# A change to a kernel

A Trainium2 kernel in raw Bass. Each change is traced through the code before it is run; then its result is given, and at the end why.

## The inputs

The reference program's inputs, by name, type and shape:

~~~text
L0_attn_x: float32 [4, 2048, 256]
L0_attn_c_attn_w: float32 [768, 256]
L0_attn_c_attn_b: float32 [768]
L0_attn_q2l_w: float32 [32, 16]
L0_attn_q2l_b: float32 [32]
L0_attn_kv2l_w: float32 [32, 16]
L0_attn_kv2l_b: float32 [32]
L0_attn_l2o_w: float32 [16, 32]
L0_attn_l2o_b: float32 [16]
L0_attn_wqk_w: float32 [32, 32]
L0_attn_wqk_b: float32 [32]
L0_attn_cproj_w: float32 [256, 256]
L0_attn_cproj_b: float32 [256]
L0_ffn_rw1: float32 [256, 1024]
L0_ffn_rb1: float32 [1024]
L0_ffn_rw2: float32 [1024, 8]
L0_ffn_rb2: float32 [8]
L0_ffn_ew1: float32 [8, 256, 1024]
L0_ffn_eb1: float32 [8, 1024]
L0_ffn_ew2: float32 [8, 1024, 256]
L0_ffn_eb2: float32 [8, 256]
~~~

## The kernel

This version passes the check below. Parts that the changes do not touch are left out, as marked.

~~~python
import itertools
from contextlib import ExitStack
import numpy as np
import concourse.bass as bass
from concourse import mybir
F32 = mybir.dt.float32
F32R = mybir.dt.float32r
BF16 = mybir.dt.bfloat16
U32 = mybir.dt.uint32
ALU = mybir.AluOpType
ACT = mybir.ActivationFunctionType
AX = mybir.AxisListType
P = 128
B, T, C = 4, 2048, 256
N = B * T
H, HD, L = 16, 16, 32
HG = P // L
G = H // HG
CH = 512
NC = T // CH
TT = CH // P
KC = C // P
SLOTS = B * G
SCALE = float(L) ** -0.5
E, CAP, HID = 8, 1024, 1024
# ... lines 26 to 34 stand in the diff
        self.nc, self.ctx, self.stage, self.side = nc, ctx, stage, side
    def sb(self, name, shape, dt=F32):
        return self.ctx.enter_context(self.nc.sbuf_tensor(f"{self.stage}_{name}", shape, dt, side=self.side))
    def ps(self, name, shape, dt=F32):
        return self.ctx.enter_context(self.nc.psum_tensor(f"{self.stage}_{name}_bank", shape, dt))
    def sem(self, name):
        return self.ctx.enter_context(self.nc.semaphore(f"{self.stage}_{name}"))
class Carried:
    def __init__(self, nc, ctx):
# ... lines 44 to 47 left out
        self.consts_in = s.sem("consts_in")
        self.rows_in = [s.sem(f"rows_in{i}") for i in range(2)]
        self.sums_in = [s.sem(f"sums_in{i}") for i in range(2)]
        self.recip_done = s.sem("recip_done")
# ... lines 52 to 58 stand in the diff
    def open_rows(self, nc, ctx):
        s = Scope(nc, ctx, "kept", side="right")
# ... lines 61 to 64 left out
        self.rw1 = s.sb("rw1", [P, KC, HID])
# ... lines 66 to 79 left out
def load_sums(sp, d, chunks, sums, done):
    rows = slice(chunks.start * H, chunks.stop * H)
# ... lines 82 to 97 left out
    UNITS = B * NC * G
# ... lines 99 to 104 left out
        sb, ps, sem = s.sb, s.ps, s.sem
# ... lines 106 to 138 left out
        raw = parts[:, 1].bitcast(F32)
        cq = raw[0:64, 0:2].rearrange("p f n -> p (f n)").rearrange("p (g c) -> p g c", g=G)
        ck = raw[0:64, 2:4].rearrange("p f n -> p (f n)").rearrange("p (g c) -> p g c", g=G)
        raw = parts[:, 2].bitcast(F32)
# ... lines 143 to 178 left out
        block = ctx.enter_context(nc.Block())
# ... lines 180 to 471 left out
    tiles, left = [0], list(range(1, TT * c))
# ... lines 473 to 499 left out
    parts, at = [], 0
    for head, tile in bank_of_edges(j, t):
        parts.append((head, tile, at, at + (tile + 1) * P))
        at = parts[-1][3]
# ... lines 504 to 532 left out
        p.before = self
# ... lines 534 to 553 left out
    def unit(self, plan):
        u = plan.u
        start = max(plan.now + OUT_OF_TILES * plan.tiled, max(plan.reduced[0] + SIGNAL, plan.last) + RELOAD)
        p = plan.copy()
        now = start + self.unit_cost[u]
        p.kind, p.now, p.last, p.tiled, p.u = "unit", now, now - self.parts[u][-1] / 2400 - MATMUL, False, u + 1
        drained = now - MATMUL + DRAIN
        if self.diagonal[u]:
            vector = (drained + 0.192 if drained > p.vector else p.vector) + sum(MASKED_MAX[n] for n in self.parts[u])
        else:
            vector = max(p.vector, drained + 0.038) + 0.598
        p.reduced = p.reduced[1:] + (vector + 0.075,)
        vector += self.vector_extra.get(u, 0.0)
        if u in self.rows_after:
            p.rows += ((self.rows_after[u], vector + ROWS_PUT),)
        p.vector = vector
        return p
# ... lines 571 to 605 left out
        p.ready, p.weighed = p.ready[1:], p.weighed[1:] + (p.now + DRAIN,)
# ... lines 607 to 624 left out
        p.ready, p.rows, p.read = (), (), 0.0
        p.before = p.kind = None
        plans = [p]
        for _ in range(NU + NS + NK):
# ... lines 629 to 644 left out
        self.total = plan.now
# ... lines 646 to 662 left out
def attend(nc, a, d, kept, first):
# ... lines 664 to 668 left out
    with ExitStack() as ctx:
        s = Scope(nc, ctx, "att")
        sb, ps, sem = s.sb, s.ps, s.sem
# ... lines 672 to 677 left out
        empty_rows = sb("empty_rows", [P, 8, ROW])
        empty_ids = sb("empty_ids", [P, 8])
# ... lines 680 to 688 left out
        empty_set = sem("empty_set")
# ... lines 690 to 703 left out
        block = ctx.enter_context(nc.Block())
# ... lines 705 to 715 left out
        def _(sp):
# ... lines 717 to 726 left out
            def put_shift(n):
                sp.wait_ge(rows_ready, n + 1)
                for part in range(2):
                    row = q_tile(n)[3 * L + part:3 * L + part + 1].rearrange("w j (t n) -> w (j t) n", n=P)
                    for at in range(0, P, L):
                        rows = slice(at + part * HG * TT, at + (part + 1) * HG * TT)
                        sp.dma_start(row[:, :, at:at + L].bitcast(F32), max_rows[rows, n % 2]).then_inc(shift_in[n % 2], 16)
# ... lines 734 to 737 left out
            def empty(i):
                if i < E:
                    sp.dma_start(disp_rows[i], empty_rows[:].rearrange("p r c -> p (r c)")).then_inc(disp_zeroed, 16)
                else:
                    sp.dma_start(more_rows, empty_rows[:, :, 0:C]).then_inc(disp_zeroed, 16)
            def first_rows():
                for i in range(2):
                    sp.wait_ge(y_out[i], 16 * G * NC // 2)
# ... lines 746 to 752 stand in the diff
            def spread_recips():
# ... lines 754 to 757 left out
            sp.dma_start(empty_ids[:], a["empty_ids"]).then_inc(late_in, 16)
# ... lines 759 to 763 left out
            sp.wait_ge(empty_set, 2)
# ... lines 765 to 857 left out
        def _(act):
            def read_acc(n):
                act.wait_ge(weighted, LAST_STEP[n])
                if n >= 2:
                    act.wait_ge(y_out[n % 2], 16 * (n // 2))
                nc.scalar.activation(y_raw[:, n % 2], acc[:], ACT.Copy).then_inc(acc_read, 1)
            read_next = 0
            for h, (k, j, heads) in enumerate(GROUPS):
                q0 = first_query(k)
                if k >= PROBS and j == 0:
                    act.wait_ge(weighted, k - PROBS + 1)
                act.wait_ge(scored, h + 1)
                nc.scalar.activation(probs[:, k % PROBS, j:j + heads, q0:CH],
                                     score_ps[h % SCOREB][:, 0:heads * (CH - q0)].rearrange("p (j n) -> p j n", j=heads),
                                     ACT.Exp).then_inc(exped, 1)
                while read_next < CHUNKS and h == read_after(read_next):
                    read_acc(read_next)
                    read_next += 1
        @block.gpsimd
        def _(pool):
            nc.gpsimd.memset(k_st[3 * L:3 * L + 2, 0:NC - 1].bitcast(F32), 1.0).then_inc(ones_set, 1)
            pool.wait_ge(ones_set, 1)
# ... lines 880 to 886 stand in the diff
                if k == FIRST_STEP[1]:
                    pool.wait_ge(masked, TT)
                    nc.gpsimd.memset(k_st[3 * L:3 * L + 2, NC - 1:].bitcast(F32), 1.0).then_inc(ones_set, 1)
# ... lines 890 to 894 left out
                pool.sem_inc(kept.due, 1)
# ... lines 896 to 898 left out
            pool.wait_ge(kept.consts_in, 32)
            pool.wait_ge(kept.rows_in[0], 48)
            nc.gpsimd.tensor_tensor(kept.xr[:], kept.xr[:], kept.b_out[:].unsqueeze(1).broadcast_to([P, TT, C]),
                                    ALU.add).then_inc(kept.biased, 1)
        @block.vector
        def _(dve):
            dve.wait_ge(kept.consts_in, 32)
# ... lines 906 to 954 left out
EPS = 1e-5
SUBS = 2
DROPPED = 65536
def mix_and_route(nc, a, d, kept, early):
    NCH = B * NC
    ROUND = 4
    BATCHES = slice(EARLY, EARLY + P // H), slice(EARLY + P // H, NCH)
    with ExitStack() as ctx:
        s = Scope(nc, ctx, "mix")
        sb, ps, sem = s.sb, s.ps, s.sem
        rw1 = kept.rw1
# ... lines 966 to 972 left out
        before = sb("before", [P, P], BF16)
        ones_b = sb("ones_b", [P, P], BF16)
        rev = sb("rev", [P, E])
# ... lines 976 to 978 left out
        sums = [sb(f"sums{i}", [(batch.stop - batch.start) * H, CH]) for i, batch in enumerate(BATCHES)]
# ... lines 980 to 986 stand in the diff
        x1 = sb("x1", [P, ROUND, TT, ROW])
        stats = sb("stats", [P, SUBS, TT, 6])
        moments = sb("moments", [P, SUBS, TT, 2])
        std = sb("std", [P, SUBS, TT])
        rstd = sb("rstd", [P, SUBS, TT])
        shift = sb("shift", [P, SUBS, TT])
# ... lines 993 to 1017 left out
        consts_in = sem("consts_in")
        set_up = sem("set_up")
# ... lines 1020 to 1024 left out
        stats_done = sem("stats_done")
        moments_done = sem("moments_done")
        std_done = sem("std_done")
        rstd_done = sem("rstd_done")
        norm_ready = sem("norm_ready")
# ... lines 1030 to 1050 left out
        block = ctx.enter_context(nc.Block())
# ... lines 1052 to 1058 left out
        z_rows = d["z"][0:N].rearrange("(i p t) c -> i p t c", p=P, t=TT)
# ... lines 1060 to 1071 left out
        def ready(engine, signal, value):
            if value > 0:
                engine.wait_ge(signal, value)
# ... lines 1075 to 1237 left out
        def _(act):
            def deviation(c):
                ready(act, moments_done, count(c, TT, TT))
                nc.scalar.activation(std[:, c[1] % SUBS], moments[:, c[1] % SUBS, :, 1], ACT.Sqrt,
                                     bias=eps[:]).then_inc(std_done, 1)
            def norm(c, tiles):
                sub, buf = c[1] % SUBS, c[1] % ROUND
                ready(act, norm_ready, count(c, 1, 1))
                ready(act, rows_free, count(c, 1, 1 - ROUND))
                ready(act, x1_out[buf], count(c, 16, 0, bufs=ROUND))
                for t in tiles:
                    nc.scalar.activation(x1[:, buf, t, 0:C], z[:, sub, t], ACT.Identity, bias=shift[:, sub, t:t + 1],
                                         scale=rstd[:, sub, t:t + 1]).then_inc(x1_done, 1)
            def step(c):
# ... lines 1252 to 1256 left out
                for m in range(MC):
                    ready(act, hid_ready, count(c, MC, m + 1))
                    nc.scalar.activation(hid[:, m], hid_ps[m % 2][:], ACT.Relu, bias=rb1[:, m:m + 1]).then_inc(hid_done, 1)
                    if m == 4 and ahead:
                        deviation(after(c, 1))
                    if m >= 5 and ahead:
                        norm(after(c, 1), range(m - 5, TT if m == MC - 1 else m - 4))
# ... lines 1264 to 1270 stand in the diff
            deviation((0, 0))
            norm((0, 0), range(TT))
# ... lines 1273 to 1275 left out
        def _(dve):
# ... lines 1277 to 1281 left out
            def scale_y(c):
# ... lines 1283 to 1287 left out
                for k in range(KC):
                    nc.vector.tensor_tensor(yt[:, k], yk[buf][:, k], rk[buf][:, k], ALU.mult).then_inc(y_scaled, 1)
# ... lines 1290 to 1292 left out
            def moments_of(c):
                sub = c[1] % SUBS
                for i in range(2):
                    ready(dve, mixed, count(c, 2, i + 1))
                    ready(dve, biased, count(c, 1, 1))
                    if c[1] >= SUBS:
                        ready(dve, x1_done, count(c, TT, TT - TT * SUBS))
                    x = kept.xr if is_first(c) else xb[:, sub]
                    nc.vector.tensor_tensor(z[:, sub, 2 * i:2 * i + 2], mix_ps[i][:], x[:, 2 * i:2 * i + 2],
                                            ALU.add).then_inc(z_done, 1)
                    if is_first(c) and i == 0:
                        scale_y((0, 1))
                for t in range(TT):
                    if t % 2 == 0:
                        ready(dve, z_done, count(c, 2, t // 2 + 1))
                    nc.vector.bn_stats(stats[:, sub, t], z[:, sub, t]).then_inc(stats_done, 1)
                for t in range(TT):
                    ready(dve, stats_done, count(c, TT, t + 1))
                    dve.sem_inc(kept.due, 1)
                    nc.vector.bn_aggr(moments[:, sub, t], stats[:, sub, t]).then_inc(moments_done, 1)
                ready(dve, std_done, count(c, 1, 1))
                nc.vector.reciprocal(rstd[:, sub], std[:, sub]).then_inc(rstd_done, 1)
                ready(dve, rstd_done, count(c, 1, 1))
                nc.vector.scalar_tensor_tensor(shift[:, sub], moments[:, sub, :, 0], -1.0, rstd[:, sub],
                                               ALU.mult, ALU.mult).then_inc(norm_ready, 1)
# ... lines 1318 to 1349 left out
            def place(c, n):
                v = nc.vector
                sub, ci = c[1] % SUBS, c[0] * ROUND + c[1]
# ... lines 1353 to 1357 left out
                flat = rank[:].rearrange("p k t -> p (k t)")
                n += chained(c, n, [
                    lambda: v.tensor_reduce(pos[:], at_pos[:].rearrange("p k t e -> p (k t) e"), AX.X, ALU.add),
                    lambda: v.tensor_scalar(fits[:], pos[:], float(CAP), None, ALU.is_lt),
                    lambda: v.tensor_scalar(off[:], fits[:], -float(DROPPED), float(DROPPED + E * CAP), ALU.mult, ALU.add),
                    lambda: v.scalar_tensor_tensor(slot[:], flat, -float(CAP), pos[:], ALU.mult, ALU.add)])
# ... lines 1364 to 1370 stand in the diff
            def step(c):
                split_x1(c)
# ... lines 1373 to 1382 left out
            nc.vector.memset(rw2[:, :, E:L], 0.0).then_inc(prepared, 1)
            ready(dve, rw1_split, 1)
            nc.vector.tensor_tensor(rw1_low[:], rw1[:], rw1_high[:].bitcast(F32), ALU.subtract).then_inc(prepared, 1)
# ... lines 1386 to 1391 left out
class ExpertOperands:
    def __init__(self, nc, ctx, a):
# ... lines 1394 to 1396 left out
        self.rev = s.sb("rev", [P, E])
        self.w1 = s.sb("w1", [P, SUBS, KC, HID])
        self.w2 = s.sb("w2", [P, SUBS, MC, C])
# ... lines 1400 to 1402 left out
        self.due = s.sem("due")
# ... lines 1404 to 1412 left out
    def load_first(self, sp):
        sp.dma_start(self.ident[:], self.a["ident"]).then_inc(self.ident_in, 16)
        sp.dma_start(self.rev[:], self.a["rev"]).then_inc(self.ident_in, 16)
# ... lines 1416 to 1436 stand in the diff
        w2_low = sb("w2_low", [P, SUBS, MC, C], F32R)
        rows_high = sb("rows_high", [P, 2, KC, CH], F32R)
        rows_low = sb("rows_low", [P, 2, KC, CH], F32R)
        hid = sb("hid", [P, 2, CH])
        hid_high = sb("hid_high", [P, MC, CH], F32R)
# ... lines 1442 to 1451 stand in the diff
        rows_high_done = sem("rows_high_done")
        turned_copied = sem("turned_copied")
        hid_high_done = sem("hid_high_done")
        hid_ready = sem("hid_ready")
        hid_done = sem("hid_done")
# ... lines 1457 to 1479 stand in the diff
                    sp.wait_ge(weights_split, 2 * (e - SUBS + 1))
# ... lines 1481 to 1503 stand in the diff
            def turn(q):
                pe.wait_ge(rows_in[q % RING], 16 * (q // RING + 1))
# ... lines 1506 to 1511 left out
            def first(q):
                sub = q // 2 % SUBS
                if q % 2 == 0:
                    pe.wait_ge(weights_split, 2 * (q // 2) + 1)
# ... lines 1516 to 1548 left out
        def _(act):
            def high_w1(e):
# ... lines 1551 to 1554 left out
                nc.scalar.activation(w1_high[:, sub], w1[:, sub], ACT.Copy).then_inc(weights_high, 1)
            def high_w2(e):
                nc.scalar.activation(w2_high[:, e % SUBS], w2[:, e % SUBS], ACT.Copy).then_inc(weights_high, 1)
            def rows_of(q):
                for k in range(KC):
                    act.wait_ge(turned, KC * q + k + 1)
# ... lines 1561 to 1566 stand in the diff
            for q in range(HALVES):
                sub = q // 2 % SUBS
                if q % 2 == 0:
                    act.wait_ge(b_in[sub], 32 * (q // 2 // SUBS + 1))
                for m in range(MC):
# ... lines 1572 to 1574 left out
                    nc.scalar.activation(hid_high[:, m], hid_ps[m % 4][:], ACT.Relu, bias=b1[:, sub, m:m + 1])
                    if MC * q + m >= 2:
# ... lines 1577 to 1589 stand in the diff
            def low_weights(e, i):
                w, high, low = layers[i]
                dve.wait_ge(weights_high, 2 * e + i + 1)
                nc.vector.tensor_tensor(low[:, e % SUBS], w[:, e % SUBS], high[:, e % SUBS].bitcast(F32),
                                        ALU.subtract).then_inc(weights_split, 1)
            def rows_of(q):
                for k in range(KC):
# ... lines 1597 to 1619 stand in the diff
                    dve.wait_ge(b_in[sub], 32 * (q // 2 // SUBS + 1))
                for i in range(2):
# ... lines 1622 to 1731 stand in the diff
    angle = np.outer(np.arange(T, dtype=f), inv).astype(f)
    cos = np.tile(np.repeat(np.cos(angle), 2, axis=1).T, (HG, 1)).astype(f)
    sin = np.tile(np.repeat(np.sin(angle), 2, axis=1).T, (HG, 1)).astype(f)
    rot = np.zeros((2, P, P), f)
    even = np.arange(0, P, 2)
# ... lines 1737 to 1746 stand in the diff
        "edge": np.where(np.arange(CH)[None, :] - (CH - P) > row[:, None], NEG, 0.0).astype(f),
    }
def laid_out(w):
# ... lines 1750 to 1754 left out
    bias = w["L0_attn_c_attn_b"]
    return {
# ... lines 1757 to 1763 left out
        "b_small": np.stack([np.tile(w[f"L0_attn_{n}_b"], HG) for n in ("q2l", "kv2l", "wqk")], axis=1),
# ... lines 1765 to 1768 left out
        "l2o_b": np.tile(w["L0_attn_l2o_b"], HG)[:, None],
# ... lines 1770 to 1776 left out
        "eb2": np.tile(w["L0_ffn_eb2"][:, None, :], (1, P, 1)),
    }
def program(nc, a, out):
# ... lines 1780 to 1792 left out
    kept = Carried(nc, kept_ctx)
# ... lines 1794 to 1798 left out
    with ExitStack() as expert_ctx:
# ... lines 1800 to 1807 stand in the diff
    nc = bacc.Bacc("TRN2", target_bir_lowering=False, num_devices=1)
    arrays = {**laid_out({k: np.asarray(v) for k, v in inputs.items()}), **const_arrays()}
# ... lines 1810 to 1816 left out
~~~

## The check

Each version is built for the chip and then run in the instruction-level simulator with its race detector on. The run must end, and the outputs must be finite and agree with the reference within bounds. A version can fail by a data race, a semaphore race, a deadlock, NaN or inf, wrong values, a read of memory that it has not written, or a refusal by the build. The simulator fills memory that was never written with NaN and refuses most reads of bytes that still belong to an earlier tile. The race detector takes semaphore waits and drains, with what follows from them, as order. Queue order serves between TensorE's matmuls and transposes, except in the row-tile case below; on another engine it does not order a compute instruction's write after an earlier compute instruction's read, whatever the distance. It also counts as data races, when nothing orders them, two engines on one PSUM bank and 32-partition quadrant, reads included; two matmuls from different row tiles of one tiling mode into one bank and quadrant; and two Pool instructions in which different Q7 cores both read or both write the same 16 partitions, the cores being counted from each operand's start partition. A wait on an engine's compute instruction covers its earlier compute instructions. Most reads of SBUF or PSUM bytes last written under another tensor's name are refused, padding included.

## Change 1, to the kernel above

~~~diff
--- before.py
+++ after.py
@@ -26,9 +26,9 @@
 MC = HID // P
 NEG = -1.0e30
 LEAST = -3.0e38
-TAGS = 3
+TAGS = 4
 ROW = C + TAGS
-ROW_ID, FIRST, GAP = C, C + 1, C + 2
+ROW_ID, FIRST, GAP = C, C + 2, C + 3
 EARLY = 2
 class Scope:
     def __init__(self, nc, ctx, stage, side="left"):
@@ -52,7 +52,6 @@
         self.recips_out = s.sem("recips_out")
         self.recip_in = [s.sem(f"recip_in{i}") for i in range(2)]
         self.y_out = [s.sem(f"y_out{i}") for i in range(2)]
-        self.rw1_in = s.sem("rw1_in")
         self.due = s.sem("due")
         self.biased = s.sem("biased")
         self.y_scaled = s.sem("y_scaled")
@@ -746,7 +745,7 @@
                 load_sums(sp, d, slice(0, EARLY), kept.sums[:], kept.sums_in[0])
                 load_values(sp, d, 0, kept.yk, kept.rows_in[0])
                 sp.dma_start(kept.xr[:], x_src[0]).then_inc(kept.rows_in[0], 16)
-                sp.dma_start(kept.rw1[:], a["rw1"].rearrange("(k p) n -> p k n", p=P)).then_inc(kept.rw1_in, 16)
+                sp.dma_start(kept.rw1[:], a["rw1"].rearrange("(k p) n -> p k n", p=P)).then_inc(kept.consts_in, 16)
             def first_recips():
                 sp.wait_ge(kept.recip_done, 1)
                 store_recips(sp, d, slice(0, EARLY), kept.sums[:], kept.recips_out)
@@ -880,7 +879,7 @@
             nc.gpsimd.memset(empty_rows[:], 0.0).then_inc(empty_set, 1)
             pool.wait_ge(late_in, 16)
             pool.wait_ge(empty_set, 1)
-            nc.gpsimd.tensor_copy(empty_rows[:, :, ROW_ID].bitcast(U32), empty_ids[:]).then_inc(empty_set, 1)
+            nc.gpsimd.tensor_copy(empty_rows[:, :, ROW_ID:ROW_ID + 2].bitcast(U32), empty_ids[:].unsqueeze(2).broadcast_to([P, 8, 2])).then_inc(empty_set, 1)
             zero = pool.to_reg(0.0)
             for k in range(NK):
                 g, c, kt = KS[k]
@@ -980,7 +979,7 @@
         xr = [kept.xr[:], sb("xr", [P, TT, C])[:]]
         eps = sb("eps", [P, 1])
         root = sb("root", [P, 1])
-        row_ids = sb("row_ids", [P, B * NC, TT])
+        row_ids = sb("row_ids", [P, B * NC, TT, 2])
         yt = sb("yt", [P, KC, CH])
         xb = sb("xb", [P, SUBS, TT, C])
         z = sb("z", [P, SUBS, TT, C])
@@ -1264,7 +1263,7 @@
                 ready(act, l2_ready, count(c, 1, 1))
                 ready(act, logits_ready, count(c, 1))
                 nc.scalar.activation(l2[:], l2_ps[:], ACT.Copy).then_inc(l2_copied, 1)
-            ready(act, kept.rw1_in, 16)
+            ready(act, kept.consts_in, 48)
             nc.scalar.activation(rw1_high[:], rw1[:], ACT.Copy).then_inc(rw1_split, 1)
             ready(act, set_up, 1)
             nc.scalar.activation(root[:], eps[:], ACT.Sqrt)
@@ -1364,7 +1363,7 @@
                 ready(dve, rows_free, count(c, 1, -1))
                 n += chained(c, n, [lambda: v.tensor_tensor(scatter_idx[:, sub], slot[:], off[:], ALU.add)])
                 tags = x1[:, c[1] % ROUND]
-                v.tensor_copy(tags[:, :, ROW_ID].bitcast(U32), row_ids[:, ci])
+                v.tensor_copy(tags[:, :, ROW_ID:ROW_ID + 2].bitcast(U32), row_ids[:, ci])
                 v.tensor_copy(tags[:, :, FIRST], rank[:, 0])
                 v.tensor_tensor(tags[:, :, GAP], top[:, 1], top[:, 0], ALU.subtract).then_inc(slots_done, 1)
                 assert n == STEPS, n
@@ -1416,21 +1415,40 @@
         for sub in range(SUBS):
             self.load_weights(sp, sub, sub)
             self.load_biases(sp, sub, sub)
-def experts(nc, a, d, early):
-    HALVES = 2 * E
-    RING = 4
+HALVES = 2 * E
+LAST = HALVES - 2
+LOADED_IN = {10: (0, 1, 2), 11: (3, 4, 5), 12: (6, 7, 8), 13: (9, 10), 14: (11, 12, 13, 14, 15)}
+STATS_FIRST = {11: ("c1", "c2"), 12: ("c5",), 13: ("c7", "c8"), 14: ("h10", "h11"), 15: ("c13", "h12")}
+STATS_SECOND = {10: ("c0",), 11: ("c3", "c4"), 12: ("c6",), 13: ("c9", "c10"), 14: ("c11", "c12"), 15: ("h13", "c14", "c15")}
+UNITS = [u for q in range(10, HALVES) for u in STATS_FIRST.get(q, ()) + STATS_SECOND[q]] + ["h14", "h15"]
+AT = {u: i for i, u in enumerate(UNITS)}
+def norms_in(q):
+    return STATS_SECOND.get(q - 1, ()) + STATS_FIRST.get(q, ())
+NORMED = [u for q in range(11, HALVES) for u in sorted(norms_in(q), key=lambda u: u[0] == "c")]
+NORMED += ["h13", "c14", "c15", "h14", "h15"]
+def is_chunk(u):
+    return u[0] == "c"
+def number(u):
+    return int(u[1:])
+def results(u, of_chunk, of_half):
+    return sum(of_chunk if is_chunk(v) else of_half for v in NORMED[:NORMED.index(u) + 1])
+STORED_IN = ((0, 6), (6, 9), (9, 11), (11, 16))
+def experts(nc, a, d, early, out):
+    RING = 3
+    SPARE = 5
     with ExitStack() as ctx:
         s = Scope(nc, ctx, "exp")
         sb, ps, sem = s.sb, s.ps, s.sem
         ident, rev, w1, w2, b1, b2 = early.ident, early.rev, early.w1, early.w2, early.b1, early.b2
         ident_in, w_in, b_in = early.ident_in, early.w_in, early.b_in
-        rows = sb("rows", [P, RING, TT, ROW])
-        row_ids = sb("row_ids", [P, RING, TT], U32)
-        is_first = sb("is_first", [P, RING, TT])
-        other = sb("other", [P, RING, TT])
-        ratio = sb("ratio", [P, RING, TT])
-        total = sb("total", [P, RING, TT])
-        share = sb("share", [P, RING, TT])
+        rows = sb("rows", [P, RING, TT, C])
+        tags = sb("tags", [P, HALVES, TT, TAGS])
+        ids = sb("ids", [P, HALVES, TT, 2], U32)
+        is_first = sb("is_first", [P, E, 2 * TT])
+        other = sb("other", [P, E, 2 * TT])
+        ratio = sb("ratio", [P, E, 2 * TT])
+        total = sb("total", [P, E, 2 * TT])
+        share = sb("share", [P, HALVES, TT])
         w1_high = sb("w1_high", [P, SUBS, KC, HID], F32R)
         w1_low = sb("w1_low", [P, SUBS, KC, HID], F32R)
         w2_high = sb("w2_high", [P, SUBS, MC, C], F32R)
@@ -1442,10 +1460,18 @@
         hid_low = sb("hid_low", [P, MC, CH], F32R)
         eo_sum = sb("eo_sum", [P, 2, TT, C])
         eo = sb("eo", [P, 2, TT, C])
+        spare = sb("spare", [P, SPARE, TT, C])
+        eps = sb("eps", [P, 1])
+        stats = sb("stats", [P, 2 * TT, 6])
+        moments = sb("moments", [P, len(UNITS), TT, 2])
+        std = sb("std", [P, len(UNITS), TT])
+        rstd = sb("rstd", [P, len(UNITS), TT])
+        shift = sb("shift", [P, len(UNITS), TT])
         xt_ps = [ps(f"xt{i}", [P, CH]) for i in range(KC)]
         hid_ps = [ps(f"hid{i}", [P, CH]) for i in range(4)]
         eo_ps = [ps(f"eo{i}", [P, 2, C]) for i in range(2)]
         rows_in = [sem(f"rows_in{i}") for i in range(RING)]
+        tags_in = sem("tags_in")
         turned = sem("turned")
         weights_high = sem("weights_high")
         weights_split = sem("weights_split")
@@ -1457,23 +1483,63 @@
         eo_ready = sem("eo_ready")
         eo_done = sem("eo_done")
         eo_weighed = sem("eo_weighed")
-        expert_added = sem("expert_added")
+        half_added = sem("half_added")
         share_step = sem("share_step")
-        other_done = sem("other_done")
         ratio_done = sem("ratio_done")
-        share_done = sem("share_done")
-        added = [sem(f"added{i}") for i in range(2)]
+        added = sem("added")
+        eps_set = sem("eps_set")
+        z_in = {}
+        gathered = [sem(f"gathered{i}") for i in range(3)]
+        stats_done = sem("stats_done")
+        moments_done = sem("moments_done")
+        std_done = sem("std_done")
+        rstd_done = sem("rstd_done")
+        norm_ready = sem("norm_ready")
+        act_result = sem("act_result")
+        pool_result = sem("pool_result")
+        dve_result = sem("dve_result")
+        stored = [sem(f"stored{i}") for i in range(len(STORED_IN))]
+        fixed = [sem(f"fixed{i}") for i in range(3)]
         block = ctx.enter_context(nc.Block())
-        rows_src = d["disp"].rearrange("(h t p) c -> h p t c", p=P, t=TT)
+        disp = d["disp"].rearrange("(h t p) c -> h p t c", p=P, t=TT)
+        z_rows = d["z"][0:N].rearrange("(i p t) c -> i p t c", p=P, t=TT)
+        out_rows = out.rearrange("b t c -> (b t) c")
+        out_chunks = out.rearrange("b (i t p) c -> (b i) p t c", p=P, t=TT)
+        def raw_weights(sub, i):
+            w = (w1, w2)[i // 2][:, sub].rearrange("p k n -> p (k n)")
+            return w[:, i % 2 * TT * C:(i % 2 + 1) * TT * C].rearrange("p (t c) -> p t c", t=TT)
+        homes = {f"c{i}": (f"spare{i}", spare[:, i]) for i in range(SPARE)}
+        homes |= {f"c{5 + i}": (f"raw{i}", raw_weights(0, i)) for i in range(4)}
+        homes |= {u: (f"raw{4 + i}", raw_weights(1, i)) for i, u in enumerate(("c9", "c10", "h10", "h11"))}
+        homes |= {f"c{11 + i}": (f"spare{i}", spare[:, i]) for i in range(SPARE)}
+        homes |= {f"h{12 + i}": (f"raw{i}", raw_weights(0, i)) for i in range(2)}
+        homes |= {f"h{LAST + i}": (f"eo{i}", eo[:, i]) for i in range(2)}
+        home_in = {}
+        loaded_at = {}
+        for i in range(B * NC):
+            place = homes[f"c{i}"][0]
+            if place not in home_in:
+                home_in[place] = sem(f"in_{place}")
+            loaded_at[i] = home_in[place], 16 * (1 + sum(homes[f"c{k}"][0] == place for k in range(i)))
+        def unit(u):
+            return homes[u][1]
         @block.sync
         def _(sp):
             def load_rows(q):
                 if q >= RING:
                     sp.wait_ge(turned, KC * (q - RING + 1))
-                    sp.wait_ge(other_done, q - RING + 1)
-                sp.dma_start(rows[:, q % RING], rows_src[q]).then_inc(rows_in[q % RING], 16)
+                sp.dma_start(rows[:, q % RING], disp[q, :, :, 0:C]).then_inc(rows_in[q % RING], 16)
+            def load_chunk(i):
+                sp.dma_start(unit(f"c{i}"), z_rows[i]).then_inc(loaded_at[i][0], 16)
+            def store_chunk(u):
+                sp.wait_ge(act_result, results(u, TT - 1, 2))
+                sp.wait_ge(pool_result, results(u, 1, 0))
+                i = number(u)
+                group = [i in range(*span) for span in STORED_IN].index(True)
+                sp.dma_start(out_chunks[i], unit(u)).then_inc(stored[group], 16)
             for q in range(RING):
                 load_rows(q)
+            sp.dma_start(tags[:], d["disp"].rearrange("(h t p) c -> p h t c", p=P, t=TT)[:, :, :, C:ROW]).then_inc(tags_in, 16)
             for q in range(HALVES):
                 e = q // 2 + SUBS
                 if q % 2 == 0 and e < E:
@@ -1481,23 +1547,98 @@
                     early.load_weights(sp, e, e % SUBS)
                 if q + RING < HALVES:
                     load_rows(q + RING)
+                if q in LOADED_IN:
+                    sp.wait_ge(half_added, q)
+                    if q == 11:
+                        sp.wait_ge(weights_split, 2 * (E - 1))
+                    if q == 13:
+                        sp.wait_ge(weights_split, 2 * E)
+                    if q == LAST:
+                        sp.wait_ge(stored[0], 16 * 6)
+                    for i in LOADED_IN[q]:
+                        load_chunk(i)
                 if q % 2 and e < E:
                     sp.wait_ge(eo_done, 2 * (q + 1))
                     early.load_biases(sp, e, e % SUBS)
+                if q > 10:
+                    for u in norms_in(q):
+                        if is_chunk(u):
+                            store_chunk(u)
+            for u in ("c14", "c15"):
+                store_chunk(u)
+            for group, (at, end) in enumerate(STORED_IN):
+                sp.wait_ge(stored[group], 16 * (end - at))
         @block.gpsimd
         def _(pool):
-            for q in range(HALVES):
-                pool.wait_ge(eo_weighed, TT * (q + 1))
+            pool.memset(eps[:], EPS).then_inc(eps_set, 1)
+            bounds = [pool.to_reg(6 * CH - 1), pool.to_reg(11 * CH - 1), pool.to_reg(N - 1)]
+            def gather(q, group):
+                for t in range(TT):
+                    pool.indirect_dma_start(
+                        unit(f"h{q}")[:, t, :], None, d["z"],
+                        bass.IndirectOffsetOnAxis(ap=ids[:, q, t, 0:1], axis=0)).then_inc(gathered[group], 16)
+            def fix(q, group):
+                pool.wait_ge(act_result, results(f"h{q}", TT - 1, 2))
+                pool.wait_ge(dve_result, results(f"h{q}", 0, 2))
                 pool.sem_inc(early.due, 1)
                 for t in range(TT):
                     pool.indirect_dma_start(
-                        d["z"], bass.IndirectOffsetOnAxis(ap=row_ids[:, q % RING, t:t + 1], axis=0),
+                        out_rows, bass.IndirectOffsetOnAxis(ap=ids[:, q, t, 1:2], axis=0),
+                        unit(f"h{q}")[:, t, :], None, bounds_check=bounds[group], oob_is_err=False,
+                    ).then_inc(fixed[group], 16)
+            def norm_chunk(u):
+                at = AT[u]
+                pool.wait_ge(norm_ready, at + 1)
+                tile = unit(u)[:, TT - 1]
+                nc.gpsimd.tensor_scalar(tile, tile, rstd[:, at, TT - 1:TT], shift[:, at, TT - 1:TT],
+                                        ALU.mult, ALU.add).then_inc(pool_result, 1)
+            def add(q):
+                pool.wait_ge(eo_weighed, TT * (q + 1))
+                for i in LOADED_IN.get(q, ()):
+                    pool.wait_ge(*loaded_at[i])
+                if q == 12:
+                    pool.wait_ge(gathered[0], 16 * 2 * TT)
+                pool.sem_inc(early.due, 1)
+                for t in range(TT):
+                    pool.indirect_dma_start(
+                        d["z"], bass.IndirectOffsetOnAxis(ap=ids[:, q, t, 0:1], axis=0),
                         eo[:, q % 2, t, :], None, compute_op=ALU.add,
-                    ).then_inc(added[q % 2], 16)
-                if q % 2:
-                    for i in range(2):
-                        pool.wait_ge(added[i], 16 * TT * (q // 2 + 1))
-                    pool.sem_inc(expert_added, 1)
+                    ).then_inc(added, 16)
+                pool.wait_ge(added, 16 * TT * (q + 1))
+                pool.sem_inc(half_added, 1)
+            for q in range(LAST):
+                add(q)
+                if q == 11:
+                    pool.wait_ge(weights_split, 2 * E)
+                    gather(10, 0)
+                    gather(11, 0)
+                if q == LAST - 1:
+                    pool.wait_ge(stored[0], 16 * 6)
+                    pool.wait_ge(stored[1], 16 * 3)
+                    gather(12, 1)
+                for u in norms_in(q + 1):
+                    if q + 1 > 10 and is_chunk(u):
+                        norm_chunk(u)
+            gather(13, 1)
+            fix(10, 0)
+            fix(11, 0)
+            gather(LAST, 2)
+            gather(LAST + 1, 2)
+            for u in norms_in(HALVES - 1):
+                if is_chunk(u):
+                    norm_chunk(u)
+            pool.wait_ge(stored[2], 16 * 2)
+            pool.wait_ge(fixed[0], 16 * 2 * TT)
+            fix(12, 1)
+            norm_chunk("c14")
+            norm_chunk("c15")
+            fix(13, 1)
+            for group, (at, end) in enumerate(STORED_IN):
+                pool.wait_ge(stored[group], 16 * (end - at))
+            pool.wait_ge(fixed[1], 16 * 2 * TT)
+            fix(LAST, 2)
+            fix(LAST + 1, 2)
+            pool.wait_ge(fixed[2], 16 * 2 * TT)
         @block.tensor
         def _(pe):
             pe.wait_ge(ident_in, 32)
@@ -1561,6 +1702,16 @@
                     if q >= 2:
                         act.wait_ge(hid_ready, MC * (q - 1))
                     nc.scalar.activation(rows_high[:, q % 2, k], xt_ps[k][:], ACT.Copy).then_inc(rows_high_done, 1)
+            def deviation(u):
+                at = AT[u]
+                act.wait_ge(moments_done, TT * (at + 1))
+                nc.scalar.activation(std[:, at], moments[:, at, :, 1], ACT.Sqrt, bias=eps[:]).then_inc(std_done, 1)
+            def norm(u):
+                at = AT[u]
+                act.wait_ge(norm_ready, at + 1)
+                for t in range(TT - 1 if is_chunk(u) else 2):
+                    nc.scalar.activation(unit(u)[:, t], unit(u)[:, t], ACT.Identity, bias=shift[:, at, t:t + 1],
+                                         scale=rstd[:, at, t:t + 1]).then_inc(act_result, 1)
             high_w1(0)
             rows_of(0)
             high_w2(0)
@@ -1577,13 +1728,25 @@
                         act.wait_ge(hid_done, MC * q + m - 1)
                     nc.scalar.activation(hid[:, m % 2], hid_ps[m % 4][:], ACT.Relu,
                                          bias=b1[:, sub, m:m + 1]).then_inc(hid_high_done, 1)
-                act.wait_ge(other_done, q + 1)
-                nc.scalar.activation(ratio[:, q % RING], other[:, q % RING], ACT.Exp).then_inc(ratio_done, 1)
+                if q == 0:
+                    act.wait_ge(share_step, 4)
+                    nc.scalar.activation(ratio[:], other[:], ACT.Exp).then_inc(ratio_done, 1)
+                if q > 10:
+                    if q == 11:
+                        act.wait_ge(eps_set, 1)
+                    for u in norms_in(q):
+                        deviation(u)
                 if q + 1 < HALVES:
                     rows_of(q + 1)
                 if q % 2 == 0 and q // 2 + 1 < E:
                     high_w1(q // 2 + 1)
                     high_w2(q // 2 + 1)
+                if q > 10:
+                    for u in sorted(norms_in(q), key=is_chunk):
+                        norm(u)
+            for u in ("h13", "c14", "c15", "h14", "h15"):
+                deviation(u)
+                norm(u)
         @block.vector
         def _(dve):
             layers = ((w1, w1_high, w1_low), (w2, w2_high, w2_low))
@@ -1597,23 +1760,21 @@
                     dve.wait_ge(rows_high_done, KC * q + k + 1)
                     nc.vector.tensor_tensor(rows_low[:, q % 2, k], xt_ps[k][:], rows_high[:, q % 2, k].bitcast(F32),
                                             ALU.subtract).then_inc(turned_copied, 1)
-            def read_tags(q):
-                at = q % RING
-                dve.wait_ge(rows_in[at], 16 * (q // RING + 1))
-                if q >= RING:
-                    dve.wait_ge(expert_added, q // 2 - 1)
-                nc.vector.tensor_copy(row_ids[:, at], rows[:, at, :, ROW_ID].bitcast(U32))
-                nc.vector.tensor_scalar(is_first[:, at], rows[:, at, :, FIRST], rev[:, q // 2:q // 2 + 1], 2.0,
-                                        ALU.is_equal, ALU.mult).then_inc(share_step, 1)
-                dve.wait_ge(share_step, 2 * q + 1)
-                nc.vector.scalar_tensor_tensor(other[:, at], is_first[:, at], -1.0, rows[:, at, :, GAP],
-                                               ALU.add, ALU.mult).then_inc(other_done, 1)
-            def weights_of(q):
-                at = q % RING
-                dve.wait_ge(ratio_done, q + 1)
-                nc.vector.tensor_scalar(total[:, at], ratio[:, at], 1.0, None, ALU.add).then_inc(share_step, 1)
-                dve.wait_ge(share_step, 2 * q + 2)
-                nc.vector.reciprocal(share[:, at], total[:, at]).then_inc(share_done, 1)
+            def read_tags():
+                flat = tags[:].rearrange("p (e h) t c -> p e (h t) c", h=2)
+                dve.wait_ge(tags_in, 16)
+                nc.vector.tensor_copy(ids[:], tags[:, :, :, 0:2].bitcast(U32)).then_inc(share_step, 1)
+                nc.vector.tensor_tensor(is_first[:], flat[:, :, :, FIRST - C], rev[:].unsqueeze(2).broadcast_to([P, E, 2 * TT]),
+                                        ALU.is_equal).then_inc(share_step, 1)
+                dve.wait_ge(share_step, 2)
+                nc.vector.tensor_scalar(is_first[:], is_first[:], 2.0, -1.0, ALU.mult, ALU.add).then_inc(share_step, 1)
+                dve.wait_ge(share_step, 3)
+                nc.vector.tensor_tensor(other[:], is_first[:], flat[:, :, :, GAP - C], ALU.mult).then_inc(share_step, 1)
+            def all_shares():
+                dve.wait_ge(ratio_done, 1)
+                nc.vector.tensor_scalar(total[:], ratio[:], 1.0, None, ALU.add).then_inc(share_step, 1)
+                dve.wait_ge(share_step, 5)
+                nc.vector.reciprocal(share[:].rearrange("p (e h) t -> p e (h t)", h=2), total[:]).then_inc(share_step, 1)
             def add_bias(q):
                 sub = q // 2 % SUBS
                 if q % 2 == 0:
@@ -1622,110 +1783,107 @@
                     dve.wait_ge(eo_ready, 2 * q + i + 1)
                     nc.vector.tensor_tensor(eo_sum[:, q % 2, 2 * i:2 * i + 2], eo_ps[i][:],
                                             b2[:, sub].unsqueeze(1).broadcast_to([P, 2, C]), ALU.add).then_inc(eo_done, 1)
-                dve.wait_ge(share_done, q + 1)
-                if q >= 2:
-                    dve.wait_ge(expert_added, q // 2)
+                if q == 0:
+                    dve.wait_ge(share_step, 6)
+                if 2 <= q < LAST:
+                    dve.wait_ge(half_added, q - 1)
+                if q == LAST:
+                    dve.wait_ge(gathered[2], 16 * 2 * TT)
                 for t in range(TT):
                     if t % 2 == 0:
                         dve.wait_ge(eo_done, 2 * q + t // 2 + 1)
-                    nc.vector.tensor_scalar(eo[:, q % 2, t], eo_sum[:, q % 2, t], share[:, q % RING, t:t + 1], None,
-                                            ALU.mult).then_inc(eo_weighed, 1)
+                    if q < LAST:
+                        nc.vector.tensor_scalar(eo[:, q % 2, t], eo_sum[:, q % 2, t], share[:, q, t:t + 1], None,
+                                                ALU.mult).then_inc(eo_weighed, 1)
+                    else:
+                        nc.vector.scalar_tensor_tensor(eo[:, q % 2, t], eo_sum[:, q % 2, t], share[:, q, t:t + 1],
+                                                       eo[:, q % 2, t], ALU.mult, ALU.add).then_inc(eo_weighed, 1)
+            def arrived(u):
+                if is_chunk(u):
+                    dve.wait_ge(*loaded_at[number(u)])
+                elif number(u) < LAST:
+                    dve.wait_ge(gathered[number(u) // 2 - 5], 16 * TT * (number(u) % 2 + 1) if number(u) >= 12 else 16 * 2 * TT)
+            def stats_of(u, t):
+                n = TT * AT[u] + t
+                if t == 0:
+                    arrived(u)
+                if not is_chunk(u) and number(u) >= LAST:
+                    dve.wait_ge(eo_weighed, TT * number(u) + t + 1)
+                if n >= 2 * TT:
+                    dve.wait_ge(moments_done, n - 2 * TT + 1)
+                nc.vector.bn_stats(stats[:, n % (2 * TT)], unit(u)[:, t]).then_inc(stats_done, 1)
+            def moments_of(u, t):
+                n = TT * AT[u] + t
+                dve.wait_ge(stats_done, n + 1)
+                nc.vector.bn_aggr(moments[:, AT[u], t], stats[:, n % (2 * TT)]).then_inc(moments_done, 1)
+            def all_moments(u):
+                for t in range(TT):
+                    stats_of(u, t)
+                for t in range(TT):
+                    moments_of(u, t)
+            def scales_of(u):
+                at = AT[u]
+                dve.wait_ge(std_done, at + 1)
+                nc.vector.reciprocal(rstd[:, at], std[:, at]).then_inc(rstd_done, 1)
+                dve.wait_ge(rstd_done, at + 1)
+                nc.vector.scalar_tensor_tensor(shift[:, at], moments[:, at, :, 0], -1.0, rstd[:, at],
+                                               ALU.mult, ALU.mult).then_inc(norm_ready, 1)
+            def norm(u):
+                at = AT[u]
+                dve.wait_ge(norm_ready, at + 1)
+                for t in range(2, TT):
+                    nc.vector.tensor_scalar(unit(u)[:, t], unit(u)[:, t], rstd[:, at, t:t + 1], shift[:, at, t:t + 1],
+                                            ALU.mult, ALU.add).then_inc(dve_result, 1)
+            def finish_half(u):
+                scales_of(u)
+                norm(u)
             dve.wait_ge(ident_in, 32)
             low_weights(0, 0)
             rows_of(0)
             low_weights(0, 1)
             for q in range(HALVES):
-                read_tags(q)
+                tiles = [(u, t) for u in STATS_FIRST.get(q, ()) for t in range(TT)]
                 for m in range(MC):
                     dve.wait_ge(hid_high_done, MC * q + m + 1)
                     nc.vector.tensor_tensor(hid_low[:, m], hid[:, m % 2], hid_high[:, m].bitcast(F32),
                                             ALU.subtract).then_inc(hid_done, 1)
+                    if m < len(tiles):
+                        stats_of(*tiles[m])
+                        if m:
+                            moments_of(*tiles[m - 1])
+                if tiles:
+                    moments_of(*tiles[-1])
+                if q == 0:
+                    read_tags()
+                if q > 10:
+                    for u in norms_in(q):
+                        scales_of(u)
                 if q + 1 < HALVES:
                     rows_of(q + 1)
                 if q % 2 == 0 and q // 2 + 1 < E:
                     low_weights(q // 2 + 1, 0)
                     low_weights(q // 2 + 1, 1)
-                weights_of(q)
-                add_bias(q)
-def normalize(nc, d, out):
-    NCH = B * NC
-    MINE = TT - 1
-    with ExitStack() as ctx:
-        s = Scope(nc, ctx, "fin")
-        sb, sem = s.sb, s.sem
-        eps = sb("eps", [P, 1])
-        z = sb("z", [P, NCH, TT, C])
-        result = sb("result", [P, NCH, TT, C])
-        stats = sb("stats", [P, NCH, TT, 6])
-        moments = sb("moments", [P, NCH, TT, 2])
-        std = sb("std", [P, NCH, TT])
-        rstd = sb("rstd", [P, NCH, TT])
-        shift = sb("shift", [P, NCH, TT])
-        set_up = sem("set_up")
-        z_in = [sem(f"z_in{i}") for i in range(NCH)]
-        stats_done = sem("stats_done")
-        moments_done = sem("moments_done")
-        std_done = sem("std_done")
-        rstd_done = sem("rstd_done")
-        norm_ready = sem("norm_ready")
-        act_result = sem("act_result")
-        pool_result = sem("pool_result")
-        stored = sem("stored")
-        block = ctx.enter_context(nc.Block())
-        out_dst = out.rearrange("b (i t p) c -> (b i) p t c", p=P, t=TT)
-        z_src = d["z"][0:N].rearrange("(i p t) c -> i p t c", p=P, t=TT)
-        @block.gpsimd
-        def _(pool):
-            pool.memset(eps[:], EPS).then_inc(set_up, 1)
-            for ci in range(NCH):
-                pool.wait_ge(norm_ready, ci + 1)
-                nc.gpsimd.tensor_scalar(result[:, ci, MINE], z[:, ci, MINE], rstd[:, ci, MINE:MINE + 1],
-                                        shift[:, ci, MINE:MINE + 1], ALU.mult, ALU.add).then_inc(pool_result, 1)
-        @block.sync
-        def _(sp):
-            for ci in range(NCH):
-                sp.dma_start(z[:, ci], z_src[ci]).then_inc(z_in[ci], 16)
-            for ci in range(NCH):
-                sp.wait_ge(act_result, MINE * (ci + 1))
-                sp.wait_ge(pool_result, ci + 1)
-                sp.dma_start(out_dst[ci], result[:, ci]).then_inc(stored, 16)
-            sp.wait_ge(stored, 16 * NCH)
-        @block.scalar
-        def _(act):
-            def deviation(ci):
-                act.wait_ge(moments_done, TT * (ci + 1))
-                nc.scalar.activation(std[:, ci], moments[:, ci, :, 1], ACT.Sqrt, bias=eps[:]).then_inc(std_done, 1)
-            def apply(ci):
-                act.wait_ge(norm_ready, ci + 1)
-                for t in range(MINE):
-                    nc.scalar.activation(result[:, ci, t], z[:, ci, t], ACT.Identity, bias=shift[:, ci, t:t + 1],
-                                         scale=rstd[:, ci, t:t + 1]).then_inc(act_result, 1)
-            act.wait_ge(set_up, 1)
-            deviation(0)
-            for ci in range(NCH):
-                if ci + 1 < NCH:
-                    deviation(ci + 1)
-                apply(ci)
-        @block.vector
-        def _(dve):
-            def moments_of(ci):
-                dve.wait_ge(z_in[ci], 16)
-                for t in range(TT):
-                    nc.vector.bn_stats(stats[:, ci, t], z[:, ci, t]).then_inc(stats_done, 1)
-                for t in range(TT):
-                    dve.wait_ge(stats_done, TT * ci + t + 1)
-                    nc.vector.bn_aggr(moments[:, ci, t], stats[:, ci, t]).then_inc(moments_done, 1)
-            def scales_of(ci):
-                dve.wait_ge(std_done, ci + 1)
-                nc.vector.reciprocal(rstd[:, ci], std[:, ci]).then_inc(rstd_done, 1)
-                dve.wait_ge(rstd_done, ci + 1)
-                nc.vector.scalar_tensor_tensor(shift[:, ci], moments[:, ci, :, 0], -1.0, rstd[:, ci],
-                                               ALU.mult, ALU.mult).then_inc(norm_ready, 1)
-            moments_of(0)
-            for ci in range(NCH):
-                if ci + 1 < NCH:
-                    moments_of(ci + 1)
-                scales_of(ci)
+                if q == 0:
+                    all_shares()
+                if q > 10:
+                    for u in norms_in(q):
+                        if not is_chunk(u):
+                            norm(u)
+                if q < HALVES - 1:
+                    for u in STATS_SECOND.get(q, ()):
+                        all_moments(u)
+                    add_bias(q)
+            all_moments("h13")
+            all_moments("c14")
+            finish_half("h13")
+            all_moments("c15")
+            scales_of("c14")
+            all_moments("h14")
+            scales_of("c15")
+            add_bias(HALVES - 1)
+            all_moments("h15")
+            finish_half("h14")
+            finish_half("h15")
 def const_arrays():
     f = np.float32
     inv = (f(1.0) / np.power(f(10000.0), np.arange(0, L, 2, dtype=f) / f(L))).astype(f)
@@ -1737,10 +1895,11 @@
     rot[0, even, even + 1], rot[0, even + 1, even] = -1.0, 1.0
     rot[1, even + 1, even], rot[1, even, even + 1] = -1.0, 1.0
     row = np.arange(P)
+    chunk, tile = np.arange(B * NC)[None, :, None], np.arange(TT)
     return {
         "cos": cos, "sin": sin, "rot": rot, "ident": np.eye(P, dtype=f),
         "rev": np.tile(E - np.arange(E, dtype=f), (P, 1)),
-        "row_ids": ((np.arange(B * NC)[None, :, None] * P + row[:, None, None]) * TT + np.arange(TT)).astype(f),
+        "row_ids": np.stack([(chunk * P + row[:, None, None]) * TT + tile, (chunk * TT + tile) * P + row[:, None, None]], axis=-1).astype(f),
         "empty_ids": (N + row[:, None] * 8 + np.arange(8)).astype(f),
         "before": (row[:, None] < row[None, :]).astype(f),
         "fold8": ((row[:, None] % L) == np.arange(E)[None, :]).astype(f),
@@ -1800,8 +1959,7 @@
         early = ExpertOperands(nc, expert_ctx, a)
         mix_and_route(nc, a, d, kept, early)
         kept_ctx.close()
-        experts(nc, a, d, early)
-    normalize(nc, d, out)
+        experts(nc, a, d, early, out)
 def kernel(**inputs):
     import concourse.bacc as bacc
     from concourse.bass_utils import run_bass_kernel_spmd
~~~

### Trace

1. The hunks in order.
 - TAGS 3→4. ROW is 260, FIRST C+2, GAP C+3.
 - `rw1_in` is removed; the rw1 load now increments `kept.consts_in`, and ACT waits for 48.
 - `empty_rows` and `x1` carry two id columns, and mix's `row_ids` gains a last dim of 2.
 - `normalize` is removed. Experts gains `tags`, `ids`, `spare`, statistics tiles, `homes`, and many semaphores (`loaded_at`, `gathered`, `stored`, `fixed`).
 - SP loads z chunks during halves 10 to 14 and stores the results. Pool adds, gathers, normalizes and scatters. ACT and DVE gain deviation, norm and statistics work. `row_ids` becomes two stacked orders.

2. Can the rw1 increments on `consts_in` satisfy the older `wait_ge(kept.consts_in, 32)`? The rw1 load is in `first_rows`, after `sp.wait_ge(y_out[i], 16 * G * NC // 2)`. DVE opens its block with the 32 wait, and attention output needs DVE's maxima (`rows_ready`), so y_out comes after 32 was reached. The Pool wait therefore finds 32 already earned by the constants. The increments' own lines and the middle of that chain are left out; the printed ones show no race. ACT's 48 is the full count.

3. The tag layout. ids occupy columns 256 and 257, FIRST 258, GAP 259. The second id is (chunk*TT+tile)*P+p, which matches `out.rearrange("b (i t p) c ...")`; the first matches z's (i p t). Both are below 2^24. Empty slots carry N+p*8+r in both columns, so output scatters beyond the bound are dropped, and z gathers use the extra rows. The shares are (2·first−1)·gap, as before.

4. Space in experts, in bytes per partition. w1, w2, four split copies, rows_high/low, hid, hid_high/low, eo_sum and eo: 167936. b1, b2, ident, rev: about 2656. rows 12288, spare 20480, tags 1024, ids 512, four 256-byte tiles plus share 1280. UNITS has 22 entries, so moments is 704 and the three others 1056; stats 192, eps 4. The sum is 208132 against about 208 KiB. It fits with padding, as far as the printed allocations go.

5. Does a home get overwritten too early? c5 lands in w1 sub 0 after `weights_split` 14, which is expert 6 split. c9 and c10 wait for 16, and so does Pool before gather(10). h12 and h13 reuse raw0 and raw1 (c5, c6); Pool waits stored[0] 96 and stored[1] 48 first. c11–c15 reuse the spares after stored[0] 96. All are closed. The bytes keep the names w1 and w2.

6. Order on z. add(10) waits for c0–c2, add(11) for c3–c5, add(12) for c6–c8 and gathered[0] 128, add(13) for c9–c10. Each add ends with `pool.wait_ge(added, 16 * TT * (q + 1))`. The Trainium skill says an accumulating DMA must wait for an earlier DMA's semaphore on the same bytes; this one does. No add to z follows half 13, because halves 14 and 15 are added in SBUF.

7. Unit orders. UNITS runs c0; c1 c2 c3 c4; c5 c6; c7 c8 c9 c10; h10 h11 c11 c12; c13 h12 h13 c14 c15; h14 h15. DVE statistics follow it, ending h13, c14, c15, h14, h15. NORMED for q=14 is h10 h11 c9 c10, matching ACT's sort; ACT gives 3 results per chunk and 2 per half. std_done and norm_ready keep AT order.

8. Deadlock near the end? DVE at q=14 needs gathered[2], issued after fix(10) and fix(11), which need ACT and DVE norms of h10 and h11. Those precede add_bias(14) on DVE, and ACT reaches them after rows_of(15), whose rows SP loaded at q=12. No cycle appears.

9. Output writes. fix(10) and fix(11) reach chunks 0–5, already stored. fix(12) waits stored[2] and fixed[0]; fix(14) waits everything stored and fixed[1] 128. Tokens within one expert are unique, so its two halves do not collide.

10. Are the gather semaphores each waited at a full total? gathered[0] is waited at 128 = both halves of 4 DMAs × 16. gathered[2] also at 128. gathered[1] is not: `16 * TT * (number(u) % 2 + 1) if number(u) >= 12` gives 64 for h12 and 128 for h13. The increments on gathered[1] are gather(12, 1), 64, and gather(13, 1), 64.

11. Does anything hold gather(13) back until gather(12) has landed, or until DVE has passed its 64 wait? After gather(12), Pool runs norm_chunk("c9") and ("c10"), waiting norm_ready from DVE at q=14, then issues gather(13). No Pool wait on gathered[1] stands between. DVE waits for h12 only at q=15, in `STATS_FIRST[15] = ("c13", "h12")`, and c9/c10's norm_ready precedes that. DVE even needs gathered[2] at q=14, whose gathers Pool issues after gather(13), so gather(13) is always issued before DVE's 64 wait.

12. Could queue order serve instead? The Trainium skill's DMA page says two DMAs through the same engine are not ordered and nothing orders the 16 engines, and warns that two in-flight DMAs sharing one semaphore can let a lower wait pass on the later one's early increments. Here 64 may be, for example, 60 from gather(12) and 4 from gather(13), with part of h12's last tile not landed. bn_stats on h12 would then race as well, but the root is the wait that different increments can meet.

13. Other shared counts: loaded_at's second use of a spare (32) follows stored[0], hence the first 16 is spent; stored and fixed are waited at group totals; `added` is drained each half. These hold.

14. Forecast: the arithmetic, space, homes and DRAM orders hold on the printed lines. The one fault found is the partial wait of 64 on gathered[1] with gather(13) always issued beforehand and gather(12) never awaited. It is a semaphore race on every schedule as an ordering matter, although the data may happen to land in time. The remaining doubt is whether the detector takes Pool-queue DMA completions as ordered.

Verdict before the run: it fails with a semaphore race (chance of passing: 20 in 100).

### Result

The version passed the check. It also gave the right result on a Trainium2 chip.

## Why change 1 passed

A near version deadlocked:

~~~text
DeadlockException: Deadlock detected!
simulate(): machine quiescent with 41 timeline(s) still parked — deadlock:
  core 0 I-36232: parked on SemWait { wait: SyncWait { sync_type: semaphore, id: 220, ant_name: Some("exp_eo_done"), wait_mode: sem_ge_imm, wait_value: Some(24), wait_reg: None }, receive_overhead_ns: 0 }
  core 0 I-36504: parked on SemWait { wait: SyncWait { sync_type: semaphore, id: 221, ant_name: Some("exp_eo_weighed"), wait_mode: sem_ge_imm, wait_value: Some(48), wait_reg: None }, receive_overhead_ns: 8 }
[cut]
~~~

From that version to this one (the hunks that bear on the fault; 18 others are left out):

~~~diff
--- before.py
+++ after.py
@@ -1548,7 +1548,4 @@
                 if q + RING < HALVES:
                     load_rows(q + RING)
-                if q % 2 and e < E:
-                    sp.wait_ge(eo_done, 2 * (q + 1))
-                    early.load_biases(sp, e, e % SUBS)
                 if q in LOADED_IN:
                     sp.wait_ge(half_added, q)
@@ -1561,4 +1558,7 @@
                     for i in LOADED_IN[q]:
                         load_chunk(i)
+                if q % 2 and e < E:
+                    sp.wait_ge(eo_done, 2 * (q + 1))
+                    early.load_biases(sp, e, e % SUBS)
                 if q > 10:
                     for u in norms_in(q):
~~~

The easiest place to break is SP at q=11, where a bias load and chunk loads both fall due. DVE runs `all_moments("c3")` and `all_moments("c4")` from `STATS_SECOND` before `add_bias(11)`, and `arrived` waits for those chunks. The printed version has SP run `load_chunk(i)` for 3, 4 and 5 first, and only then `sp.wait_ge(eo_done, 2 * (q + 1))`, value 24. The two waits just before those loads, `half_added` 11 and `weights_split` 14, are met by add(10) and the expert 6 splits made during q=10.

The near version put the bias load ahead of the chunk loads. SP then waits for eo_done 24, which only `add_bias(11)` reaches; DVE stands before it, waiting for c3, which SP has not loaded. The message fits: a wait on `exp_eo_done` 24, likely SP's, and one on `exp_eo_weighed` 48, which is Pool's `TT * (q + 1)` at q=11. DVE's entry is cut, so its place is read from the code. No other LOADED_IN half meets this: at q=13, e is 8. The deciding rule is from the code: each queue runs in program order, so a load that another engine needs must precede a wait on that engine's later result.

The trace in hindsight. The forecast was wrong. Step 12 erred, and the finding in step 14 rests on it: it assumed that "60 from gather(12) and 4 from gather(13)" could meet the 64 wait. Step 11 had already noted that DVE passes `dve.wait_ge(gathered[2], 16 * 2 * TT)` at q=14, before h12's statistics at q=15. The Trainium skill's DMA page says that on SWDGE all 16 engines post an increment for each DMA, and that each is a strongly ordered write, landing after every earlier write of its engine. The later gathers' full 128 therefore implies that gathers 12 and 13 have landed with gathered[1] at 128. The in-flight sharing warning does not reach this wait, and step 14's "on every schedule" and "gather(12) never awaited" were false. How the checker orders it is not shown. Step 3 also misnames a value: (2·first−1)·gap is `other`, and `share` is the reciprocal of 1 plus its exponential.

Step 8 looked for cycles only at q=14. It never visited q=11, where the order of `load_chunk(i)` and the bias wait in the printed SP loop decides.

To carry over. When chunk loads join an SP loop that also waits for DVE results, check for each half that every load DVE needs first is issued before that wait. Before calling a partial wait on a shared SWDGE semaphore a race, check whether the waiter has already passed a full count of later DMAs from the same queue.
